# Wider staging of the preloaded operand pieces and interleaving of their load and split with the first pipeline steps

A Trainium2 kernel in raw Bass, reviewed for correctness before it was run.

## The reference

~~~python
import numpy as np
import jax
import jax.numpy as jnp
def _softmax(x, axis=-1):
    return jax.nn.softmax(x, axis=axis)
def _gelu(x):
    return jax.nn.gelu(x, approximate=True)
def _silu(x):
    return jax.nn.silu(x)
def _sigmoid(x):
    return jax.nn.sigmoid(x)
def _layernorm(x, axis=-1, eps=1e-05):
    m = jnp.mean(x, axis=axis, keepdims=True)
    v = jnp.var(x, axis=axis, keepdims=True)
    return (x - m) / jnp.sqrt(v + eps)
def _scatter_add(tgt, idx, src, axis=0):
    return tgt.at[idx].add(src)
def _segment_sum(src, seg, n):
    return jax.ops.segment_sum(src, seg, n)
kernel_name = 'mk_decoder_postln_d1_seqx_r2_b32174'
def setup_inputs(seed: int=0):
    np.random.seed(seed)
    _w = jnp.asarray
    def _rec_inputs():
        import jax
        import jax.numpy as jnp
        _rk = jax.random.key(seed)
        x = -0.0003929 + 0.9999 * jax.random.normal(jax.random.fold_in(_rk, 1), (4, 1024, 512), jnp.float32)
        _lenS = 1024 - jax.random.randint(jax.random.fold_in(_rk, 7), (4,), 0, max(1, 1024 // 4) + 1, jnp.int32)
        _lenS2 = 1024 - jax.random.randint(jax.random.fold_in(_rk, 8), (4,), 0, max(1, 1024 // 4) + 1, jnp.int32)
        _ctx_1024P = jax.random.normal(jax.random.fold_in(_rk, 11), (4, 16, 512), jnp.float32)
        _ctx_1024c = jax.random.dirichlet(jax.random.fold_in(_rk, 511), 0.3 * jnp.ones((16,), jnp.float32), (4, 1024))
        _ctx_1024t = jnp.einsum('bsk,bkd->bsd', _ctx_1024c, _ctx_1024P)
        _ctx_1024t = _ctx_1024t * jax.lax.rsqrt(jnp.mean(jnp.square(_ctx_1024t)) + 1e-12) * 0.953939
        ctx_1024 = 2.81802e-05 + 1.00001 * (_ctx_1024t + 0.3 * jax.random.normal(jax.random.fold_in(_rk, 611), (4, 1024, 512), jnp.float32))
        return (x, ctx_1024)
    x, ctx_1024 = _rec_inputs()
    def _L0_attn_setup():
        import jax, jax.numpy as jnp
        import numpy as np
        N_HEAD = 16
        N_FEAT = 512
        CONTEXT_SIZES = (21, 41)
        HEADS_PER_SCALE = N_HEAD // len(CONTEXT_SIZES)
        MAX_C = max(CONTEXT_SIZES)
        def _chunk(x, c):
            pad = (c - 1) // 2
            T = x.shape[1]
            xp = jnp.pad(x, ((0, 0), (pad, pad), (0, 0)))
            idx = jnp.arange(T)[:, None] + jnp.arange(c)[None, :]
            return xp[:, idx, :]
        key = jax.random.key(seed)
        ks = jax.random.split(key, 7)
        B, T, D = (2, 1024, N_FEAT)
        s = 1.0 / np.sqrt(D)
        return {'query': jax.random.normal(ks[0], (B, T, D), jnp.float32), 'key': jax.random.normal(ks[1], (B, T, D), jnp.float32), 'value': jax.random.normal(ks[2], (B, T, D), jnp.float32), 'W_in': jax.random.normal(ks[3], (D, D), jnp.float32) * s, 'W_attn': jax.random.normal(ks[4], (N_HEAD * MAX_C, D), jnp.float32) * s, 'W_out': jax.random.normal(ks[5], (D, D), jnp.float32) * s, 'scale_weights': jnp.ones((len(CONTEXT_SIZES),), jnp.float32) / len(CONTEXT_SIZES)}
    _L0_attn_all = _L0_attn_setup()
    _L0_attn_in = {k: v for k, v in _L0_attn_all.items() if k in ('key', 'value', 'W_in', 'W_attn', 'W_out', 'scale_weights')}
    del _L0_attn_all
    def _L0_xattn_setup():
        import jax, jax.numpy as jnp
        import numpy as np
        B, L, D = (4, 2048, 512)
        key = jax.random.key(seed)
        k1, k2 = jax.random.split(key)
        Q = jax.random.normal(k1, (B, L, D), dtype=jnp.float32)
        K = jax.random.normal(k2, (B, L, D), dtype=jnp.float32)
        return {'Q': Q, 'K': K}
    _L0_xattn_all = _L0_xattn_setup()
    _L0_xattn_in = {k: v for k, v in _L0_xattn_all.items() if k in ()}
    del _L0_xattn_all
    def _L0_ffn_setup():
        import jax, jax.numpy as jnp
        import numpy as np
        D = 512
        E = 8
        key = jax.random.key(seed)
        ks = jax.random.split(key, 7)
        s = 1.0 / np.sqrt(D)
        x = jax.random.normal(ks[0], (4, 1024, D), dtype=jnp.float32)
        Wg = jax.random.uniform(ks[1], (D, E), minval=-s, maxval=s, dtype=jnp.float32)
        bg = jax.random.uniform(ks[2], (E,), minval=-s, maxval=s, dtype=jnp.float32)
        W1 = jax.random.uniform(ks[3], (E, D, D), minval=-s, maxval=s, dtype=jnp.float32)
        b1 = jax.random.uniform(ks[4], (E, D), minval=-s, maxval=s, dtype=jnp.float32)
        W2 = jax.random.uniform(ks[5], (E, D, D), minval=-s, maxval=s, dtype=jnp.float32)
        b2 = jax.random.uniform(ks[6], (E, D), minval=-s, maxval=s, dtype=jnp.float32)
        return {'x': x, 'Wg': Wg, 'bg': bg, 'W1': W1, 'b1': b1, 'W2': W2, 'b2': b2}
    _L0_ffn_all = _L0_ffn_setup()
    _L0_ffn_in = {k: v for k, v in _L0_ffn_all.items() if k in ('Wg', 'bg', 'W1', 'b1', 'W2', 'b2')}
    del _L0_ffn_all
    return {'x': x, 'ctx_1024': ctx_1024, 'L0_attn_key': _L0_attn_in['key'], 'L0_attn_value': _L0_attn_in['value'], 'L0_attn_W_in': _L0_attn_in['W_in'], 'L0_attn_W_attn': _L0_attn_in['W_attn'], 'L0_attn_W_out': _L0_attn_in['W_out'], 'L0_attn_scale_weights': _L0_attn_in['scale_weights'], 'L0_ffn_Wg': _L0_ffn_in['Wg'], 'L0_ffn_bg': _L0_ffn_in['bg'], 'L0_ffn_W1': _L0_ffn_in['W1'], 'L0_ffn_b1': _L0_ffn_in['b1'], 'L0_ffn_W2': _L0_ffn_in['W2'], 'L0_ffn_b2': _L0_ffn_in['b2']}
def reference(x, ctx_1024, L0_attn_key, L0_attn_value, L0_attn_W_in, L0_attn_W_attn, L0_attn_W_out, L0_attn_scale_weights, L0_ffn_Wg, L0_ffn_bg, L0_ffn_W1, L0_ffn_b1, L0_ffn_W2, L0_ffn_b2):
    import jax
    import jax.numpy as jnp
    def _L0_attn_ref(query, key, value, W_in, W_attn, W_out, scale_weights):
        import jax, jax.numpy as jnp
        import numpy as np
        N_HEAD = 16
        N_FEAT = 512
        CONTEXT_SIZES = (21, 41)
        HEADS_PER_SCALE = N_HEAD // len(CONTEXT_SIZES)
        MAX_C = max(CONTEXT_SIZES)
        def _chunk(x, c):
            pad = (c - 1) // 2
            T = x.shape[1]
            xp = jnp.pad(x, ((0, 0), (pad, pad), (0, 0)))
            idx = jnp.arange(T)[:, None] + jnp.arange(c)[None, :]
            return xp[:, idx, :]
        B, T, D = query.shape
        x = jnp.einsum('btd,ed->bte', query, W_in)
        attn = jnp.einsum('btd,ed->bte', jax.nn.relu(x), W_attn)
        sw = jax.nn.softmax(scale_weights)
        out = jnp.zeros_like(query)
        for i, c in enumerate(CONTEXT_SIZES):
            sh = i * HEADS_PER_SCALE
            eh = sh + HEADS_PER_SCALE
            w = attn[:, :, sh * c:eh * c].reshape(B, T, HEADS_PER_SCALE, c)
            w = jax.nn.softmax(w, axis=-1)
            hd = D // HEADS_PER_SCALE
            xc = _chunk(x, c).reshape(B, T, c, HEADS_PER_SCALE, hd)
            out_i = jnp.einsum('bthc,btchd->bthd', w, xc).reshape(B, T, D)
            out = out + sw[i] * out_i
        return jnp.einsum('btd,ed->bte', out, W_out)
    def _L0_xattn_ref(Q, K):
        import jax, jax.numpy as jnp
        import numpy as np
        B, L, D = (4, 2048, 512)
        scores = jnp.einsum('btd,bsd->bts', K, K)
        Lq = Q.shape[1]
        mask = jnp.tril(jnp.ones((Lq, Lq), dtype=scores.dtype))
        scores = scores * mask[None, :, :]
        Q_proj = jnp.einsum('bts,bsd->btd', scores, Q)
        return Q + Q_proj
    def _L0_ffn_ref(x, Wg, bg, W1, b1, W2, b2):
        import jax, jax.numpy as jnp
        import numpy as np
        D = 512
        E = 8
        N, T, d = x.shape
        x_flat = x.reshape(N * T, d)
        logits = x_flat @ Wg + bg
        probs = jax.nn.softmax(logits, axis=-1)
        assignments = jnp.argmax(probs, axis=-1)
        h = jnp.einsum('nd,edh->neh', x_flat, W1) + b1[None]
        h = jax.nn.gelu(h, approximate=False)
        eo = jnp.einsum('neh,ehd->ned', h, W2) + b2[None]
        selected = jnp.take_along_axis(eo, assignments[:, None, None], axis=1)[:, 0, :]
        w = jnp.take_along_axis(probs, assignments[:, None], axis=1)
        out = (w * selected).reshape(N, T, d)
        return out
    x = _layernorm(x + _L0_attn_ref(x, L0_attn_key, L0_attn_value, L0_attn_W_in, L0_attn_W_attn, L0_attn_W_out, L0_attn_scale_weights), axis=-1)
    x = _layernorm(x + _L0_xattn_ref(x, ctx_1024), axis=-1)
    x = _layernorm(x + _L0_ffn_ref(x, L0_ffn_Wg, L0_ffn_bg, L0_ffn_W1, L0_ffn_b1, L0_ffn_W2, L0_ffn_b2), axis=-1)
    return x
_drawn_inputs = setup_inputs
def setup_inputs(seed=0):
    import zlib
    import numpy as np
    out = dict(_drawn_inputs(seed))
    spreads = {'L0_attn_scale_weights': (0.5, 0.6)}
    factors = {'L0_ffn_bg': 5.442, 'L0_ffn_b1': 24.482, 'L0_ffn_b2': 8.0}
    for name, (base, spread) in spreads.items():
        noise = np.random.default_rng([zlib.crc32(name.encode()), seed]).standard_normal(out[name].shape)
        drawn = base * np.exp(spread * noise) if base else spread * noise
        out[name] = jnp.asarray(drawn.astype(out[name].dtype))
    for name, factor in factors.items():
        out[name] = (out[name] * factor).astype(out[name].dtype)
    return out
~~~

## The kernel before

This version passed the check below.

Parts that the change does not touch are left out, as marked.

~~~python
from contextlib import ExitStack
import numpy as np
import concourse.bass as bass
from concourse import mybir
F32 = mybir.dt.float32
F16 = mybir.dt.float16
I32 = mybir.dt.int32
ALU = mybir.AluOpType
ACT = mybir.ActivationFunctionType
AX = mybir.AxisListType.X
P = 128
EPS = 1e-5
WEIGHT_SCALE = 64.0
SCORE_SCALE = 1.0 / 16.0
RING = 3
def decoder_layer(nc, x, xT, ctxT, winT, wattnT, woutT, scale_w, wg, bg, w1, b1, w2, b2, out):
    B, T, D = x.shape
    E = wg.shape[1]
    NT = T // P
    DC = D // P
    NTOK = B * T
    SIZES = (21, 41)
    HEADS = 8
    HD = D // HEADS
    C0, C1 = SIZES
    L0, L1 = HEADS * C0, HEADS * C1
    NL = L0 + L1
    L1_AT = HEADS * C1
    assert wattnT.shape[1] == 2 * HEADS * C1 and NT == 8 and DC == 4
    SIDE = 32
    BAND = P + 2 * SIDE
    SHIFT = SIDE - (C1 - 1) // 2
    BROW = HEADS * BAND
    SKEW = BROW + 1
    REGION = NTOK + P
    SLOTS = 5
    GROUPS = -(-(NTOK // P + E - 1) // SLOTS)
    PAGES = GROUPS * SLOTS
    TROW = 8
    assert SLOTS < TROW
    TAB = (GROUPS + 1) * TROW
    ROWS = E * REGION + P
    ROWLEN = D + 4
    NO_TOKEN = 2 * NTOK
    skew_dram = nc.dram_tensor("skew_dram", (2, P * SKEW), F32, kind="Internal").ap()
    sorted_dram = nc.dram_tensor("sorted_dram", (ROWS, ROWLEN), F32, kind="Internal").ap()
    wsplit_dram = nc.dram_tensor("wsplit_dram", (E, DC, P, 4 * D), F16, kind="Internal").ap()
# ... lines 48 to 50 left out
    with ctx:
        def sb(name, shape, dt, stack=ctx):
            return stack.enter_context(nc.sbuf_tensor(name, shape, dt))
        def sem(name):
            return ctx.enter_context(nc.semaphore(name))
        banks = [ctx.enter_context(nc.psum_tensor(f"bank{i}", [P, 512], F32)) for i in range(8)]
        EXPERT = DC * 4 * D
        W_AT = (nc.sbuf_top - 2 * E * EXPERT) // 32 * 32
        ws = nc.alloc_sbuf_tensor_at("ws", [P, E * EXPERT], F16, offset=W_AT)
        EARLY_E = 2
        early_in = sem("early_in")
        late_in = sem("late_in")
        def load_expert(eng, e):
            o = (E - 1 - e) * EXPERT
            eng.dma_start(ws[:, o:o + EXPERT].rearrange("p (c n) -> p c n", c=DC),
                          wsplit_dram[e, :, :, :].rearrange("c p n -> p c n")).then_inc(early_in if e < EARLY_E else late_in, 16)
        ident = sb("ident", [P, P], F32)
        ident16 = sb("ident16", [P, P], F16)
# ... lines 69 to 77 left out
        with mix:
# ... lines 79 to 87 left out
            XT = mb("XT", [P, 2, 4, DC, P], F16)
            KT = mb("KT", [P, 2, DC, T], F16)
# ... lines 90 to 110 left out
            NBLK = NT * (NT + 1) // 2
            PT = mb("PT", [P, 2, NBLK * P], F16)
# ... lines 113 to 134 left out
            karr = mb("karr", [P, TAB], F32)
            passed = stage[:, :, :].rearrange("p a n -> p (a n)")[:, 0:2 * TAB * E].rearrange("p (k n e) -> p k n e", k=2, e=E)
            tabf = kstage[:, 0:2, 0:TAB]
            first_early = W_AT + 2 * (E - EARLY_E) * EXPERT
            assert nc.sbuf_base <= first_early, (nc.sbuf_base, first_early)
            passed_wait = sem("passed_wait")
            consts = sem("consts")
            consts_in = sem("consts_in")
            zero_out = sem("zero_out")
            stage_in = [sem("stage_in0"), sem("stage_in1")]
            split_h = sem("split_h")
            split_l = sem("split_l")
            xt_in = sem("xt_in")
            kt_in = sem("kt_in")
            xt_h = sem("xt_h")
            xt_l = sem("xt_l")
            kt_h = sem("kt_h")
            kt_l = sem("kt_l")
            e_in = [sem("e_in0"), sem("e_in1")]
# ... lines 154 to 186 left out
            dve_chain = sem("dve_chain")
            pool_chain = sem("pool_chain")
            rlog_done = sem("rlog_done")
            rexp_done = sem("rexp_done")
            onehot_done = sem("onehot_done")
            slot_done = sem("slot_done")
            rows_out = [sem(f"rows_out{i}") for i in range(4)]
            tables_done = sem("tables_done")
            pads_out = sem("pads_out")
            KT_tiles = KT[:, :, :, :].rearrange("p k c (j t) -> p k j c t", t=P)
            def w_piece(src, buf, c, cols):
                return ("w", src, buf[:, 0, c:c + 2, :], buf[:, 1, c:c + 2, :], c, cols)
            def t_piece(src, buf, tile_, slot_):
                return ("t", src, buf[:, 0, slot_, :, :], buf[:, 1, slot_, :, :], tile_, None)
            WIN = [w_piece(winT, win, c, ((0, 0, D),)) for c in range(0, DC, 2)]
            WATTN = [w_piece(wattnT, wattn, c, ((0, 0, L0), (L1_AT, L0, L1))) for c in range(0, DC, 2)]
            WOUT = [w_piece(woutT, wout, c, ((0, 0, D),)) for c in range(0, DC, 2)]
            XLEAD = 3
            pieces = WIN + [t_piece(xT, XT, i, i) for i in range(XLEAD)] + WATTN + WOUT + \
                [t_piece(ctxT, KT_tiles, i, i) for i in range(NT)]
            X0_SPLIT = len(WIN) + 1
            WATTN_SPLIT = len(WIN) + XLEAD + len(WATTN)
            slot_level = [0, 0]
            piece_level = []
            for n, p in enumerate(pieces):
                slot_level[n % 2] += 16 * (len(p[5]) if p[0] == "w" else 1)
                piece_level.append(slot_level[n % 2])
            def staged(n):
                p = pieces[n]
                if p[0] == "t":
                    return stage[:, n % 2, 0:DC * P].rearrange("p (c t) -> p c t", c=DC), 1.0
                w = sum(x[2] for x in p[5])
                return stage[:, n % 2, 0:2 * w].rearrange("p (c n) -> p c n", c=2), WEIGHT_SCALE
            TAIL = 5
            BACK, MIX, GATE, ROUTE = 2, 3, 4, 5
            def tile(s, b, phase, lag=0):
                i = s - lag
                if phase == "last":
                    return (i, b) if 0 <= i < NT else None
                if i >= 0:
                    return i, b
                return (i + NT, b - 1) if phase == "loop" else None
# ... lines 229 to 241 left out
            CHAIN_PER = {"dve": 152, "pool": 8, "none": 0}
# ... lines 243 to 288 left out
            SCORE_WIDTHS = [(512, 512), (384, 512), (256, 512), (128, 512), (256, 256), (128, 256), (256,), (128,)]
# ... lines 290 to 293 left out
            BAND_ITEMS = [("own", h, 4) for h in range(0, HEADS, 4)] + [("sides", j, min(4, HEADS + 1 - j)) for j in range(0, HEADS + 1, 4)]
            EARLY = 3
# ... lines 296 to 320 left out
            BLK = [sum(NT - jj for jj in range(j)) for j in range(NT)]
# ... lines 322 to 330 left out
            xit = xit_bank[:, :].bitcast(F16).rearrange("p (k c t) -> p k c t", k=2, c=DC)
            outT = outT_bank[:, :].rearrange("p (c t) -> p c t", c=DC)
            assert E == 2 * B and NT == 2 * DC
            w1_rows = w1.rearrange("e d n -> (e d) n")
            w2_rows = w2.rearrange("e d n -> (e d) n")
            block = mix.enter_context(nc.Block())
            @block.sync
            def _(sp):
                chain.update(n=0, base=0, who="none")
                sp.dma_start(sw_sb[:, :], scale_w.rearrange("(a n) -> a n", a=1).broadcast_to([P, 2])).then_inc(consts_in, 16)
                sp.dma_start(bg_sb[:, :], bg.rearrange("(a n) -> a n", a=1).broadcast_to([P, E])).then_inc(consts_in, 16)
                sp.dma_start(wg_sb[:, :, :], wg.rearrange("(c p) e -> p c e", p=P)).then_inc(consts_in, 16)
                for n, (kind, src, _, _, c, cols) in enumerate(pieces):
                    if n >= 2:
                        sp.wait_ge(split_l, n - 1)
                    dst, _ = staged(n)
                    if kind == "t":
                        sp.dma_start(dst, src[0, :, c * P:(c + 1) * P].rearrange("(c p) t -> p c t", p=P)).then_inc(stage_in[n % 2], 16)
                    else:
                        for s0, d0, k in cols:
                            sp.dma_start(dst[:, :, d0:d0 + k],
                                         src[c * P:(c + 2) * P, s0:s0 + k].rearrange("(c p) n -> p c n", p=P)
                                         ).then_inc(stage_in[n % 2], 16)
                sp.wait_ge(consts, 1)
                for k in range(2):
                    sp.dma_start(skew_dram[k, :].rearrange("(p n) -> p n", p=P), band[:, k, 0:SKEW]).then_inc(zero_out, 16)
                sp.dma_start(sorted_dram[E * REGION:ROWS, :], zrow[:, :]).then_inc(zero_out, 16)
                sp.wait_ge(zero_out, 48)
                sp.wait_ge(split_l, len(pieces))
                x_rows = x.rearrange("b t d -> (b t) d")
                xT_rows = xT.rearrange("b d t -> (b d) t")
                ctxT_rows = ctxT.rearrange("b d t -> (b d) t")
                def step(s, b, phase):
                    if t := tile(s, b, phase):
                        i, tb = t
                        ahead = i + XLEAD
                        rows = (b if ahead < NT else (b + 1) % B) * D
                        if phase == "loop" or s > 0:
# ... lines 369 to 380 left out
                            sp.wait_ge(e_l, at(b, s - 1))
                        alone(sp)
                        row = (b * 2 + s // DC) * D + (s % DC) * P
                        for k, w_rows in enumerate((w1_rows, w2_rows)):
                            sp.dma_start(stage[:, s % 2, k * D:(k + 1) * D], w_rows[bass.ds(row, P), :]).then_inc(e_in[s % 2], 16)
                        if phase == "loop" or i >= 4:
                            sp.wait_ge(y1_done, at(b, i - 3))
                            alone(sp)
                        sp.dma_start(xrow[:, i % 4, :], x_rows[bass.ds(b * T + i * P, P), :]).then_inc(x_in[i % 4], 16)
                        sp.wait_ge(wsum_done, at(b, i + 1))
                        alone(sp)
                        if phase == "loop" or i >= 2:
                            sp.wait_ge(band_in[i % 2], dma_at(b, i - 2, 2))
                        alone(sp)
                        rows = skew_dram[i % 2, :].rearrange("(t n) -> t n", n=SKEW)[:, 0:BROW]
                        sp.dma_start(rows.rearrange("t (h n) -> t h n", h=HEADS)[:, :, SHIFT:SHIFT + C1],
                                     wwin[:, i % 2, :, :]).then_inc(skew_out[i % 2], 16)
                        sp.wait_ge(skew_out[i % 2], dma_at(b, i, 2))
                        alone(sp)
# ... lines 400 to 412 left out
                        load_expert(sp, s - NT)
                steps(sp, step)
                sp.wait_ge(xt_in, 16 * B * NT)
                sp.wait_ge(kt_in, 16 * (B * NT - MIX))
            @block.scalar
            def _(act):
                chain.update(n=0, base=0, who="none")
                for s_ in (xih_done, rth_done, exp_done, oth_done, y1h_done, ring_h, rexp_done, xt_h, kt_h, e_h):
                    act.sem_inc(s_, 1)
                for n, p in enumerate(pieces):
                    act.wait_ge(stage_in[n % 2], piece_level[n])
                    src, scale = staged(n)
                    nc.scalar.activation(p[2], src, ACT.Copy, scale=scale).then_inc(split_h, 1)
                act.wait_ge(dve_chain, 2)
                nc.scalar.activation(sw_tmp[:, 2:4], sw_tmp[:, 0:2], ACT.Exp).then_inc(rexp_done, 1)
                def high(s, b, phase, kind, n, dst, src, scale):
                    act.wait_ge(ring_full, ring.done(phase, s, b, kind, n))
                    nc.scalar.activation(dst, src, ACT.Copy, scale=scale).then_inc(ring_h, 1)
                def step(s, b, phase):
                    def bands(lo, hi_):
                        for n in range(lo, hi_):
                            src, hi, _ = band_views(n, ring_bank(phase, s, "band", n))
# ... lines 435 to 438 left out
                    if front:
                        act.wait_ge(xi_ready, at(b, s + 1))
                        nc.scalar.activation(xi[:, s % 4, 0, :], xi_bank[:, :], ACT.Copy,
                                             scale=1.0 / WEIGHT_SCALE).then_inc(xih_done, 1)
                    if back:
                        bands(EARLY, len(BAND_ITEMS))
                    if t := tile(s, b, phase, ROUTE):
                        act.wait_ge(rlog_done, at(t[1], t[0] + 1))
                        nc.scalar.activation(rexp[:, :], less_top[:, :], ACT.Exp).then_inc(rexp_done, 1)
                    if t := tile(s, b, phase, MIX):
# ... lines 449 to 451 left out
                    if back:
                        act.wait_ge(outT_ready, at(back[1], back[0] + 1))
                        nc.scalar.activation(oT[:, 0, :, :], outT, ACT.Copy).then_inc(oth_done, 1)
                    if front:
                        act.wait_ge(xit_ready, at(b, s + 1))
                        nc.scalar.activation(rT[:, 0, :, :], xit[:, 0, :, :], ACT.Relu).then_inc(rth_done, 1)
                        act.wait_ge(xt_in, b * (16 * NT) + 16 * (s + 1))
                        nc.scalar.activation(XT[:, 0, (s + XLEAD) % 4, :, :], xstage[:, :, :], ACT.Copy).then_inc(xt_h, 1)
                        if t := tile(s, b, phase, MIX):
                            act.wait_ge(kt_in, t[1] * (16 * NT) + 16 * (t[0] + 1))
                            nc.scalar.activation(KT_tiles[:, 0, t[0], :, :], kstage[:, :, :], ACT.Copy).then_inc(kt_h, 1)
                        act.wait_ge(e_in[s % 2], b * (16 * NT) + 32 * (s // 2 + 1))
                        if phase == "loop" or s >= 2:
                            act.wait_ge(e_out[s % 2], dma_at(b, s - 2, 2))
                        nc.scalar.activation(ehalf[:, s % 2, 0, :], stage[:, s % 2, :], ACT.Copy, scale=WEIGHT_SCALE).then_inc(e_h, 1)
                        act.wait_ge(lsub_done, at(b, s + 1, 2))
                        nc.scalar.activation(ee[:, :], ee[:, :], ACT.Exp, scale=1.0 / WEIGHT_SCALE).then_inc(exp_done, 1)
                    if back:
                        i, tb = back
                        act.wait_ge(y1_done, at(tb, i + 1))
                        nc.scalar.activation(y1s[:, i, 0, :], y1[:, i % 4, :], ACT.Copy).then_inc(y1h_done, 1)
                steps(act, step)
            @block.tensor
            def _(pe):
                chain.update(n=0, base=0, who="none")
                def split_product(dst, stat, mov, chunks, first=True, last=True):
                    n = 0
                    for c in range(chunks):
# ... lines 480 to 487 left out
                def step(s, b, phase):
# ... lines 489 to 511 left out
                    if front:
                        if phase == "first" and s < XLEAD:
                            pe.wait_ge(split_l, X0_SPLIT + s)
                        else:
                            pe.wait_ge(xt_l, at(b, s - XLEAD + 1))
                        if phase == "loop" or s > 0:
                            pe.wait_ge(xil_done, at(b, s))
# ... lines 519 to 533 left out
                    if mixed:
                        j = mixed[0]
                        if phase == "first":
                            pe.wait_ge(split_l, len(pieces))
                        else:
                            pe.wait_ge(kt_l, at(mixed[1] - 1, NT))
# ... lines 540 to 544 left out
                    if back:
                        i, tb = back
                        pe.wait_ge(ring_done, ring.done(phase, s, b, "band", len(BAND_ITEMS) - 1))
                        pe.wait_ge(xc_done, at(tb, i + 1))
                        if phase != "first" or i > 0:
# ... lines 550 to 578 left out
                    if front:
                        pe.wait_ge(rt_done, at(b, s + 1))
                        if phase == "first" and s == 0:
                            pe.wait_ge(split_l, WATTN_SPLIT)
                        else:
                            pe.wait_ge(lsub_done, at(b, s, 2))
                        split_product(logit_bank[:, 0:NL], lambda a, c: rT[:, a, c, :],
                                      lambda m, c: wattn[:, m, c, :], DC).then_inc(logits_ready, 1)
                    if gate:
                        pe.wait_ge(ring_done, ring.done(phase, s, b, "y2T", 0))
                        bank = acquire("gate", 0)
                        for c in range(DC):
                            ins = nc.tensor.matmul(bank[:, 0:E], yT[:, c, :], wg_sb[:, c, :], start=(c == 0), stop=(c == DC - 1))
                        ins.then_inc(ring_full, 1)
                    if back:
                        i, tb = back
                        pe.wait_ge(otl_done, at(tb, i + 1))
                        prods.before(pe, z_done, 1, phase, s, b, "wout")
                        split_product(prod_bank[:, :], lambda a, c: oT[:, a, c, :],
                                      lambda m, c: wout[:, m, c, :], DC).then_inc(prod_ready, 1)
                pe.wait_ge(consts_in, 48)
                steps(pe, step)
            @block.gpsimd
            def _(pool):
                chain.update(n=0, base=0, who="pool")
                for s_ in (wsum_done, rstd_done, masked, xt_l, kt_l):
# ... lines 605 to 630 left out
                def step(s, b, phase):
                    front, back, mixed, route = (tile(s, b, phase, lag) for lag in (0, BACK, MIX, ROUTE))
                    def rstd(what):
                        pool.wait_ge(var_done, prods.done(phase, s, b, what))
                        nc.gpsimd.tensor_tensor(st[:, 9:10], st[:, 8:9], half_neg[:, :], ALU.pow).then_inc(rstd_done, 1)
                    if route:
                        i, tb = route
                        pool.wait_ge(slot_done, at(tb, i + 1))
                        alone(pool)
                        nc.gpsimd.indirect_dma_start(out=sorted_dram, out_offset=bass.IndirectOffsetOnAxis(ap=slot[:, i % 4:i % 4 + 1], axis=0),
                                                     in_=yrow[:, i % 4, :], in_offset=None).then_inc(rows_out[i % 4], 16)
                    if mixed:
                        pool.wait_ge(ring_done, ring.done(phase, s, b, "scores", 0))
# ... lines 644 to 652 left out
                    if front:
                        pool.wait_ge(xt_h, at(b, s + 1))
                        nc.gpsimd.tensor_tensor(XT[:, 1, (s + XLEAD) % 4, :, :], xstage[:, :, :], XT[:, 0, (s + XLEAD) % 4, :, :],
                                                ALU.subtract).then_inc(xt_l, 1)
                        if t := tile(s, b, phase, MIX):
                            pool.wait_ge(kt_h, at(t[1], t[0] + 1))
                            nc.gpsimd.tensor_tensor(KT_tiles[:, 1, t[0], :, :], kstage[:, :, :], KT_tiles[:, 0, t[0], :, :],
                                                    ALU.subtract).then_inc(kt_l, 1)
                        i = s
                        pool.wait_ge(inv_done, at(b, i + 1))
# ... lines 663 to 674 left out
                for e in range(E):
                    nc.gpsimd.indirect_dma_start(out=sorted_dram, out_offset=bass.IndirectOffsetOnAxis(ap=pad_idx[:, e:e + 1], axis=0),
                                                 in_=zrow[:, :], in_offset=None).then_inc(pads_out, 16)
                pool.wait_ge(pads_out, 16 * E)
                for i in range(4):
                    pool.wait_ge(rows_out[i], 16 * (B * NT // 4))
            @block.vector
            def _(dve):
                chain.update(n=0, base=0, who="dve")
                for s_ in (xil_done, xc_done, rt_done, lsub_done, inv_done, otl_done, z_done, var_done, y1_done, y1l_done,
                           y2_done, ring_done, rlog_done, onehot_done, slot_done, e_l):
                    dve.sem_inc(s_, 1)
                def link(ins, own=False):
                    linked(dve, dve_chain, ins, own)
                for n, p in enumerate(pieces):
                    dve.wait_ge(split_h, n + 1)
                    src, scale = staged(n)
                    nc.vector.scalar_tensor_tensor(out=p[3], in0=src, scalar=scale, in1=p[2], op0=ALU.mult,
                                                   op1=ALU.subtract).then_inc(split_l, 1)
                    if n == 0:
                        dve.wait_ge(consts_in, 48)
                        link(nc.vector.reduce_max(st[:, 0:1], sw_sb[:, :], axis=AX))
                        link(nc.vector.tensor_scalar(sw_tmp[:, 0:2], sw_sb[:, :], st[:, 0:1], None, ALU.subtract))
                dve.wait_ge(rexp_done, 2)
                link(nc.vector.reduce_sum(st[:, 1:2], sw_tmp[:, 2:4], axis=AX))
                link(nc.vector.reciprocal(st[:, 2:3], st[:, 1:2]))
                link(nc.vector.tensor_scalar(sw_sb[:, :], sw_tmp[:, 2:4], st[:, 2:3], None, ALU.mult))
                dve.wait_ge(consts, 4)
                def step(s, b, phase):
                    front, back = tile(s, b, phase), tile(s, b, phase, BACK)
                    mixed, gate, route = (tile(s, b, phase, lag) for lag in (MIX, GATE, ROUTE))
                    def bands(lo, hi_):
                        for n in range(lo, hi_):
                            dve.wait_ge(ring_h, splits.done(phase, s, b, "band", n))
                            src, hi, low = band_views(n, ring_bank(phase, s, "band", n))
                            nc.vector.tensor_tensor(low, src, hi, ALU.subtract).then_inc(ring_done, 1)
                    def normed(what, eps, to):
                        dve.wait_ge(z_done, prods.done(phase, s, b, what))
                        link(nc.vector.bn_stats(st[:, 0:6], z[:, :]), own=True)
                        link(nc.vector.bn_aggr(st[:, 6:8], st[:, 0:6]))
                        nc.vector.tensor_scalar(st[:, 8:9], st[:, 7:8], eps, None, ALU.add).then_inc(var_done, 1)
                        dve.wait_ge(rstd_done, prods.done(phase, s, b, what))
                        return nc.vector.tensor_scalar(to, z[:, :], st[:, 6:7], st[:, 9:10], ALU.subtract, ALU.mult)
# ... lines 718 to 731 left out
                    if route:
                        dve.wait_ge(ring_done, ring.all_before(phase, s, b))
                        link(nc.vector.reduce_max(rmin[:, :], lg[:, :], axis=AX))
                        nc.vector.tensor_scalar(less_top[:, :], lg[:, :], rmin[:, :], None, ALU.subtract).then_inc(rlog_done, 1)
                        dve.wait_ge(rlog_done, at(route[1], route[0] + 1))
                        link(nc.vector.scalar_tensor_tensor(out=rkey[:, :], in0=less_top[:, :], scalar=0.0, in1=e_less[:, :],
                                                            op0=ALU.is_equal, op1=ALU.mult))
                        link(nc.vector.tensor_reduce(rmin[:, :], rkey[:, :], AX, ALU.min))
                        nc.vector.tensor_scalar(onehot[:, :], e_less[:, :], rmin[:, :], None, ALU.is_equal).then_inc(onehot_done, 1)
                    if back:
                        bands(0, EARLY)
                    if front:
                        dve.wait_ge(xih_done, at(b, s + 1))
                        nc.vector.scalar_tensor_tensor(out=xi[:, s % 4, 1, :], in0=xi_bank[:, :], scalar=1.0 / WEIGHT_SCALE,
                                                       in1=xi[:, s % 4, 0, :], op0=ALU.mult, op1=ALU.subtract).then_inc(xil_done, 1)
                    if back:
                        bands(EARLY, len(BAND_ITEMS))
# ... lines 749 to 766 left out
                    if mixed:
                        for n, (c0, w) in enumerate(score_pieces(mixed[0])):
                            dve.wait_ge(ring_h, splits.done(phase, s, b, "scores", n))
                            o = BLK[mixed[0]] * P + c0
                            nc.vector.scalar_tensor_tensor(out=PT[:, 1, o:o + w], in0=ring_bank(phase, s, "scores", n)[:, 0:w],
                                                           scalar=SCORE_SCALE, in1=PT[:, 0, o:o + w],
                                                           op0=ALU.mult, op1=ALU.subtract).then_inc(ring_done, 1)
                    if back:
                        dve.wait_ge(oth_done, at(back[1], back[0] + 1))
                        nc.vector.tensor_tensor(oT[:, 1, :, :], outT, oT[:, 0, :, :], ALU.subtract).then_inc(otl_done, 1)
                    if front:
                        dve.wait_ge(rth_done, at(b, s + 1))
                        nc.vector.scalar_tensor_tensor(out=rT[:, 1, :, :], in0=rT[:, 0, :, :], scalar=0.0, in1=xit[:, 1, :, :],
                                                       op0=ALU.is_gt, op1=ALU.mult).then_inc(rt_done, 1)
                    if mixed:
                        i, tb = mixed
                        dve.wait_ge(prod_ready, prods.done(phase, s, b, "mix"))
                        nc.vector.scalar_tensor_tensor(out=z[:, :], in0=prod_bank[:, :], scalar=0.5 / SCORE_SCALE, in1=y1[:, i % 4, :],
                                                       op0=ALU.mult, op1=ALU.add).then_inc(z_done, 1)
                        if phase != "first" or i >= 4:
                            dve.wait_ge(rows_out[i % 4], dma_at(tb, i - 4, 4))
                        normed("mix", EPS / 4, yrow[:, i % 4, 0:D]).then_inc(y2_done, 1)
                    if front:
# ... lines 790 to 798 left out
                        for k in range(2):
                            nc.vector.tensor_tensor(es[k], ls[k], mx[:, k, :].unsqueeze(2).broadcast_to([P, HEADS, SIZES[k]]),
                                                    ALU.subtract).then_inc(lsub_done, 1)
                    if gate:
                        dve.wait_ge(ring_full, ring.done(phase, s, b, "gate", 0))
                        nc.vector.tensor_tensor(lg[:, :], ring_bank(phase, s, "gate", 0)[:, 0:E], bg_sb[:, :], ALU.add).then_inc(ring_done, 1)
                    if front:
                        dve.wait_ge(e_h, at(b, s + 1))
                        nc.vector.scalar_tensor_tensor(out=ehalf[:, s % 2, 1, :], in0=stage[:, s % 2, :], scalar=WEIGHT_SCALE,
                                                       in1=ehalf[:, s % 2, 0, :], op0=ALU.mult, op1=ALU.subtract).then_inc(e_l, 1)
                        dve.wait_ge(exp_done, at(b, s + 1))
                        for k in range(2):
                            link(nc.vector.reduce_sum(sm[:, k, :], es[k], axis=AX))
                        link(nc.vector.reciprocal(sm[:, :, :], sm[:, :, :]))
                        nc.vector.tensor_tensor(sm[:, :, :], sm[:, :, :], sw_sb[:, :].unsqueeze(2).broadcast_to([P, 2, HEADS]),
                                                ALU.mult).then_inc(inv_done, 1)
                    if back:
                        i, tb = back
                        dve.wait_ge(prod_ready, prods.done(phase, s, b, "wout"))
                        dve.wait_ge(x_in[i % 4], dma_at(tb, i, 4))
                        if mixed:
                            dve.wait_ge(y2_done, at(mixed[1], mixed[0] + 1))
                        nc.vector.scalar_tensor_tensor(out=z[:, :], in0=prod_bank[:, :], scalar=1.0 / WEIGHT_SCALE, in1=xrow[:, i % 4, :],
                                                       op0=ALU.mult, op1=ALU.add).then_inc(z_done, 1)
                        normed("wout", EPS, y1[:, i % 4, :]).then_inc(y1_done, 1)
                        dve.wait_ge(y1_done, at(tb, i + 1))
                        dve.wait_ge(y1h_done, at(tb, i + 1))
                        nc.vector.tensor_tensor(y1s[:, i, 1, :], y1[:, i % 4, :], y1s[:, i, 0, :], ALU.subtract).then_inc(y1l_done, 1)
                steps(dve, step)
                dve.wait_ge(ring_done, ring.done("last", NT + TAIL - 1, B - 1, "rank", 0))
# ... lines 829 to 853 left out
                link(nc.vector.scalar_tensor_tensor(out=tabf[:, 0, :], in0=karr[:, :], scalar=float(P), in1=tabf[:, 1, :],
                                                    op0=ALU.mult, op1=ALU.add))
                nc.vector.tensor_scalar(row_tab[:, :], tabf[:, 0, :], float(E * REGION), None, ALU.min).then_inc(tables_done, 1)
                dve.wait_ge(tables_done, 1)
            mix.pop_all().close()
        ffn = ExitStack()
        with ffn:
# ... lines 861 to 894 left out
            F_PER = SLOTS * 4
            block = ffn.enter_context(nc.Block())
            @block.sync
            def _(sp):
# ... lines 899 to 904 left out
                for dst, src in ((b1s, b1), (b2s, b2)):
                    sp.dma_start(dst[:, :], src.rearrange("(a e) n -> a (e n)", a=1).broadcast_to([P, E * D])).then_inc(bias_in, 16)
                for e in range(EARLY_E, E):
                    load_expert(sp, e)
# ... lines 909 to 916 left out
            @block.scalar
            def _(act):
                def pT_high(k, u):
                    act.wait_ge(pT_ready, k + 1)
                    nc.scalar.activation(pT[:, u, 0, :], pT_banks[u][:, :], ACT.Copy).then_inc(pTh_done, 1)
                def gelu(k):
                    act.wait_ge(hpre_done, k + 1)
                    nc.scalar.activation(hact[:, :], hpre[:, :], ACT.Gelu).then_inc(gelu_done, 1)
                pT_high(0, 0)
                pT_high(1, 1)
                gelu(0)
                with act.Fori(0, GROUPS) as g:
                    for u in range(SLOTS):
                        k = g * SLOTS + u
                        pT_high(g * SLOTS + (u + 2), (u + 2) % SLOTS)
                        act.wait_ge(hT_ready, k + 1)
                        nc.scalar.activation(hT[:, 0, :], hT_bank[:, :], ACT.Copy).then_inc(hTh_done, 1)
                        gelu(g * SLOTS + (u + 1))
            @block.tensor
            def _(pe):
                def transposes(bank, src, signal):
                    for c in range(DC):
                        ins = nc.tensor.transpose(bank[:, c * P:(c + 1) * P], src[:, c * P:(c + 1) * P], ident[:, :])
                    ins.then_inc(signal, 1)
                def product(bank, stat, w, col):
# ... lines 942 to 947 left out
                    return ins
                def first(k, u, col, need):
                    pe.wait_ge(late_in, need)
                    alone(pe)
# ... lines 952 to 964 left out
                with pe.Fori(0, GROUPS) as g:
                    cols = table_row(mybir.EngineType.PE, weight_tab, g, 0, (E - 1) * EXPERT)
                    needs = table_row(mybir.EngineType.PE, need_tab, g, 1, 16 * E + 1)
                    for u in range(SLOTS):
                        v = (u + 2) % SLOTS
                        pe.wait_ge(page_in[v], g * 16 + (16 if u + 2 < SLOTS else 32))
                        pe.wait_ge(pTl_done, g * SLOTS + (u + 2))
                        transposes(pT_banks[v], page[:, v, :], pT_ready)
# ... lines 973 to 975 left out
                        pe.wait_ge(hTl_done, g * SLOTS + (u + 1))
                        product(o_bank, lambda a, c: hT[:, a, c * P:(c + 1) * P], 1, cols[u]).then_inc(o_ready, 1)
            @block.gpsimd
            def _(pool):
# ... lines 980 to 991 left out
            def _(dve):
                dve.wait_ge(bias_in, 32)
                def pT_low(k, u):
                    dve.wait_ge(pTh_done, k + 1)
                    nc.vector.tensor_tensor(pT[:, u, 1, :], pT_banks[u][:, :], pT[:, u, 0, :], ALU.subtract).then_inc(pTl_done, 1)
                def hidden(k, col):
                    dve.wait_ge(h_ready, k + 1)
                    nc.vector.scalar_tensor_tensor(out=hpre[:, :], in0=h_bank[:, :], scalar=1.0 / WEIGHT_SCALE,
                                                   in1=b1s[:, bass.ds(col, D)], op0=ALU.mult, op1=ALU.add).then_inc(hpre_done, 1)
                pT_low(0, 0)
                pT_low(1, 1)
                cols = table_row(mybir.EngineType.DVE, bias_tab, 0, 0, (E - 1) * D)
                hidden(0, cols[0])
                with dve.Fori(0, GROUPS) as g:
# ... lines 1006 to 1013 left out
                    def finish(g, u):
                        dve.wait_ge(frstd_done, g * SLOTS + (u + 1))
                        nc.vector.tensor_scalar(page[:, u, 0:D], z3[:, :], st3[:, 6:7], st3[:, 9:10], ALU.subtract, ALU.mult).then_inc(y3_done, 1)
                        dve.wait_ge(y3_done, g * SLOTS + (u + 1))
                    for u in range(SLOTS):
                        pT_low(g * SLOTS + (u + 2), (u + 2) % SLOTS)
                        dve.wait_ge(hTh_done, g * SLOTS + (u + 1))
                        nc.vector.tensor_tensor(hT[:, 1, :], hT_bank[:, :], hT[:, 0, :], ALU.subtract).then_inc(hTl_done, 1)
                        if u > 0:
                            finish(g, u - 1)
                        hidden(g * SLOTS + (u + 1), cols[u + 1])
                        dve.wait_ge(o_ready, g * SLOTS + (u + 1))
                        nc.vector.scalar_tensor_tensor(out=t2[:, :], in0=o_bank[:, :], scalar=1.0 / WEIGHT_SCALE,
                                                       in1=b2s[:, bass.ds(cols[u], D)], op0=ALU.mult, op1=ALU.add).then_inc(o_read, 1)
                        dve.wait_ge(o_read, g * SLOTS + (u + 1))
                        link(nc.vector.scalar_tensor_tensor(out=z3[:, :], in0=t2[:, :], scalar=page[:, u, D:D + 1],
# ... lines 1030 to 1037 left out
def kernel(**inputs):
# ... lines 1039 to 1060 left out
    for name, v in given.items():
        v = _np.ascontiguousarray(v)
        arrays[f"in_{name}"] = v
        args.append(nc.dram_tensor(f"in_{name}", v.shape, _mybir.dt.from_np(v.dtype), kind="ExternalInput").ap())
    args.append(nc.dram_tensor("out", a["x"].shape, _mybir.dt.from_np(_np.dtype("float32")), kind="ExternalOutput").ap())
# ... lines 1066 to 1069 left out
~~~

## The change

The kernel splits its weights and the first batch's transposed inputs into fp16 high and low halves before the pipeline starts. This version gives the preload six staging slots instead of two by borrowing four from `PT`, which is idle until the first score tile. It then cuts the pieces into four groups. Only the group the first step needs is processed up front, and the output weights and context tiles are loaded and split inside the first three steps, so start-up overlaps useful work.

~~~diff
--- before.py
+++ after.py
@@ -140,9 +140,9 @@
             passed_wait = sem("passed_wait")
             consts = sem("consts")
             consts_in = sem("consts_in")
             zero_out = sem("zero_out")
-            stage_in = [sem("stage_in0"), sem("stage_in1")]
+            stage_in = [sem(f"stage_in{i}") for i in range(6)]
             split_h = sem("split_h")
             split_l = sem("split_l")
             xt_in = sem("xt_in")
             kt_in = sem("kt_in")
@@ -192,8 +192,10 @@
             slot_done = sem("slot_done")
             rows_out = [sem(f"rows_out{i}") for i in range(4)]
             tables_done = sem("tables_done")
             pads_out = sem("pads_out")
+            PT_stage = PT[:, :, :].rearrange("p k n -> p (k n)").bitcast(F32)
+            STAGES = 6
             KT_tiles = KT[:, :, :, :].rearrange("p k c (j t) -> p k j c t", t=P)
             def w_piece(src, buf, c, cols):
                 return ("w", src, buf[:, 0, c:c + 2, :], buf[:, 1, c:c + 2, :], c, cols)
             def t_piece(src, buf, tile_, slot_):
@@ -201,23 +203,31 @@
             WIN = [w_piece(winT, win, c, ((0, 0, D),)) for c in range(0, DC, 2)]
             WATTN = [w_piece(wattnT, wattn, c, ((0, 0, L0), (L1_AT, L0, L1))) for c in range(0, DC, 2)]
             WOUT = [w_piece(woutT, wout, c, ((0, 0, D),)) for c in range(0, DC, 2)]
             XLEAD = 3
-            pieces = WIN + [t_piece(xT, XT, i, i) for i in range(XLEAD)] + WATTN + WOUT + \
-                [t_piece(ctxT, KT_tiles, i, i) for i in range(NT)]
+            KTP = [t_piece(ctxT, KT_tiles, i, i) for i in range(NT)]
+            piece_groups = [WIN + [t_piece(xT, XT, i, i) for i in range(XLEAD)] + WATTN,
+                            WOUT + KTP[0:2], KTP[2:5], KTP[5:8]]
+            pieces = sum(piece_groups, [])
+            group_at = [sum(len(g) for g in piece_groups[:k]) for k in range(len(piece_groups) + 1)]
+            assert len(piece_groups) - 1 <= 3
             X0_SPLIT = len(WIN) + 1
             WATTN_SPLIT = len(WIN) + XLEAD + len(WATTN)
-            slot_level = [0, 0]
+            WOUT_SPLIT = group_at[1] + len(WOUT)
+            def piece_slot(n):
+                return n if n < 2 else 2 + (n - 2) % 4
+            slot_level = [0] * STAGES
             piece_level = []
             for n, p in enumerate(pieces):
-                slot_level[n % 2] += 16 * (len(p[5]) if p[0] == "w" else 1)
-                piece_level.append(slot_level[n % 2])
+                slot_level[piece_slot(n)] += 16 * (len(p[5]) if p[0] == "w" else 1)
+                piece_level.append(slot_level[piece_slot(n)])
             def staged(n):
-                p = pieces[n]
+                p, k = pieces[n], piece_slot(n)
+                buf = stage[:, k, :] if k < 2 else PT_stage[:, (k - 2) * 1024:(k - 1) * 1024]
                 if p[0] == "t":
-                    return stage[:, n % 2, 0:DC * P].rearrange("p (c t) -> p c t", c=DC), 1.0
+                    return buf[:, 0:DC * P].rearrange("p (c t) -> p c t", c=DC), 1.0
                 w = sum(x[2] for x in p[5])
-                return stage[:, n % 2, 0:2 * w].rearrange("p (c n) -> p c n", c=2), WEIGHT_SCALE
+                return buf[:, 0:2 * w].rearrange("p (c n) -> p c n", c=2), WEIGHT_SCALE
             TAIL = 5
             BACK, MIX, GATE, ROUTE = 2, 3, 4, 5
             def tile(s, b, phase, lag=0):
                 i = s - lag
@@ -336,28 +346,32 @@
             block = mix.enter_context(nc.Block())
             @block.sync
             def _(sp):
                 chain.update(n=0, base=0, who="none")
-                sp.dma_start(sw_sb[:, :], scale_w.rearrange("(a n) -> a n", a=1).broadcast_to([P, 2])).then_inc(consts_in, 16)
-                sp.dma_start(bg_sb[:, :], bg.rearrange("(a n) -> a n", a=1).broadcast_to([P, E])).then_inc(consts_in, 16)
-                sp.dma_start(wg_sb[:, :, :], wg.rearrange("(c p) e -> p c e", p=P)).then_inc(consts_in, 16)
-                for n, (kind, src, _, _, c, cols) in enumerate(pieces):
-                    if n >= 2:
-                        sp.wait_ge(split_l, n - 1)
-                    dst, _ = staged(n)
-                    if kind == "t":
-                        sp.dma_start(dst, src[0, :, c * P:(c + 1) * P].rearrange("(c p) t -> p c t", p=P)).then_inc(stage_in[n % 2], 16)
-                    else:
-                        for s0, d0, k in cols:
-                            sp.dma_start(dst[:, :, d0:d0 + k],
-                                         src[c * P:(c + 2) * P, s0:s0 + k].rearrange("(c p) n -> p c n", p=P)
-                                         ).then_inc(stage_in[n % 2], 16)
+                def load_pieces(group):
+                    for n in range(group_at[group], group_at[group + 1]):
+                        kind, src, _, _, c, cols = pieces[n]
+                        if n >= STAGES:
+                            sp.wait_ge(split_l, n - 3)
+                        dst, _ = staged(n)
+                        if kind == "t":
+                            sp.dma_start(dst, src[0, :, c * P:(c + 1) * P].rearrange("(c p) t -> p c t", p=P)
+                                         ).then_inc(stage_in[piece_slot(n)], 16)
+                        else:
+                            for s0, d0, k in cols:
+                                sp.dma_start(dst[:, :, d0:d0 + k],
+                                             src[c * P:(c + 2) * P, s0:s0 + k].rearrange("(c p) n -> p c n", p=P)
+                                             ).then_inc(stage_in[piece_slot(n)], 16)
+                        if n == 2:
+                            sp.dma_start(sw_sb[:, :], scale_w.rearrange("(a n) -> a n", a=1).broadcast_to([P, 2])).then_inc(consts_in, 16)
+                            sp.dma_start(bg_sb[:, :], bg.rearrange("(a n) -> a n", a=1).broadcast_to([P, E])).then_inc(consts_in, 16)
+                            sp.dma_start(wg_sb[:, :, :], wg.rearrange("(c p) e -> p c e", p=P)).then_inc(consts_in, 16)
+                load_pieces(0)
                 sp.wait_ge(consts, 1)
                 for k in range(2):
                     sp.dma_start(skew_dram[k, :].rearrange("(p n) -> p n", p=P), band[:, k, 0:SKEW]).then_inc(zero_out, 16)
                 sp.dma_start(sorted_dram[E * REGION:ROWS, :], zrow[:, :]).then_inc(zero_out, 16)
-                sp.wait_ge(zero_out, 48)
-                sp.wait_ge(split_l, len(pieces))
+                sp.wait_ge(split_l, 2)
                 x_rows = x.rearrange("b t d -> (b t) d")
                 xT_rows = xT.rearrange("b d t -> (b d) t")
                 ctxT_rows = ctxT.rearrange("b d t -> (b d) t")
                 def step(s, b, phase):
@@ -386,8 +400,12 @@
                         if phase == "loop" or i >= 4:
                             sp.wait_ge(y1_done, at(b, i - 3))
                             alone(sp)
                         sp.dma_start(xrow[:, i % 4, :], x_rows[bass.ds(b * T + i * P, P), :]).then_inc(x_in[i % 4], 16)
+                        if phase == "first" and s + 1 < len(piece_groups):
+                            load_pieces(s + 1)
+                        if phase == "first" and s == 0:
+                            sp.wait_ge(zero_out, 48)
                         sp.wait_ge(wsum_done, at(b, i + 1))
                         alone(sp)
                         if phase == "loop" or i >= 2:
                             sp.wait_ge(band_in[i % 2], dma_at(b, i - 2, 2))
@@ -418,12 +436,14 @@
             def _(act):
                 chain.update(n=0, base=0, who="none")
                 for s_ in (xih_done, rth_done, exp_done, oth_done, y1h_done, ring_h, rexp_done, xt_h, kt_h, e_h):
                     act.sem_inc(s_, 1)
-                for n, p in enumerate(pieces):
-                    act.wait_ge(stage_in[n % 2], piece_level[n])
-                    src, scale = staged(n)
-                    nc.scalar.activation(p[2], src, ACT.Copy, scale=scale).then_inc(split_h, 1)
+                def split_pieces(group):
+                    for n in range(group_at[group], group_at[group + 1]):
+                        act.wait_ge(stage_in[piece_slot(n)], piece_level[n])
+                        src, scale = staged(n)
+                        nc.scalar.activation(pieces[n][2], src, ACT.Copy, scale=scale).then_inc(split_h, 1)
+                split_pieces(0)
                 act.wait_ge(dve_chain, 2)
                 nc.scalar.activation(sw_tmp[:, 2:4], sw_tmp[:, 0:2], ACT.Exp).then_inc(rexp_done, 1)
                 def high(s, b, phase, kind, n, dst, src, scale):
                     act.wait_ge(ring_full, ring.done(phase, s, b, kind, n))
@@ -465,8 +485,10 @@
                             act.wait_ge(e_out[s % 2], dma_at(b, s - 2, 2))
                         nc.scalar.activation(ehalf[:, s % 2, 0, :], stage[:, s % 2, :], ACT.Copy, scale=WEIGHT_SCALE).then_inc(e_h, 1)
                         act.wait_ge(lsub_done, at(b, s + 1, 2))
                         nc.scalar.activation(ee[:, :], ee[:, :], ACT.Exp, scale=1.0 / WEIGHT_SCALE).then_inc(exp_done, 1)
+                        if phase == "first" and s + 1 < len(piece_groups):
+                            split_pieces(s + 1)
                     if back:
                         i, tb = back
                         act.wait_ge(y1_done, at(tb, i + 1))
                         nc.scalar.activation(y1s[:, i, 0, :], y1[:, i % 4, :], ACT.Copy).then_inc(y1h_done, 1)
@@ -591,8 +613,10 @@
                             ins = nc.tensor.matmul(bank[:, 0:E], yT[:, c, :], wg_sb[:, c, :], start=(c == 0), stop=(c == DC - 1))
                         ins.then_inc(ring_full, 1)
                     if back:
                         i, tb = back
+                        if phase == "first" and i == 0:
+                            pe.wait_ge(split_l, WOUT_SPLIT)
                         pe.wait_ge(otl_done, at(tb, i + 1))
                         prods.before(pe, z_done, 1, phase, s, b, "wout")
                         split_product(prod_bank[:, :], lambda a, c: oT[:, a, c, :],
                                       lambda m, c: wout[:, m, c, :], DC).then_inc(prod_ready, 1)
@@ -685,17 +709,19 @@
                            y2_done, ring_done, rlog_done, onehot_done, slot_done, e_l):
                     dve.sem_inc(s_, 1)
                 def link(ins, own=False):
                     linked(dve, dve_chain, ins, own)
-                for n, p in enumerate(pieces):
-                    dve.wait_ge(split_h, n + 1)
-                    src, scale = staged(n)
-                    nc.vector.scalar_tensor_tensor(out=p[3], in0=src, scalar=scale, in1=p[2], op0=ALU.mult,
-                                                   op1=ALU.subtract).then_inc(split_l, 1)
-                    if n == 0:
-                        dve.wait_ge(consts_in, 48)
-                        link(nc.vector.reduce_max(st[:, 0:1], sw_sb[:, :], axis=AX))
-                        link(nc.vector.tensor_scalar(sw_tmp[:, 0:2], sw_sb[:, :], st[:, 0:1], None, ALU.subtract))
+                def split_pieces(group):
+                    for n in range(group_at[group], group_at[group + 1]):
+                        p = pieces[n]
+                        dve.wait_ge(split_h, n + 1)
+                        src, scale = staged(n)
+                        nc.vector.scalar_tensor_tensor(out=p[3], in0=src, scalar=scale, in1=p[2], op0=ALU.mult,
+                                                       op1=ALU.subtract).then_inc(split_l, 1)
+                split_pieces(0)
+                dve.wait_ge(consts_in, 48)
+                link(nc.vector.reduce_max(st[:, 0:1], sw_sb[:, :], axis=AX))
+                link(nc.vector.tensor_scalar(sw_tmp[:, 0:2], sw_sb[:, :], st[:, 0:1], None, ALU.subtract))
                 dve.wait_ge(rexp_done, 2)
                 link(nc.vector.reduce_sum(st[:, 1:2], sw_tmp[:, 2:4], axis=AX))
                 link(nc.vector.reciprocal(st[:, 2:3], st[:, 1:2]))
                 link(nc.vector.tensor_scalar(sw_sb[:, :], sw_tmp[:, 2:4], st[:, 2:3], None, ALU.mult))
@@ -811,8 +837,10 @@
                             link(nc.vector.reduce_sum(sm[:, k, :], es[k], axis=AX))
                         link(nc.vector.reciprocal(sm[:, :, :], sm[:, :, :]))
                         nc.vector.tensor_tensor(sm[:, :, :], sm[:, :, :], sw_sb[:, :].unsqueeze(2).broadcast_to([P, 2, HEADS]),
                                                 ALU.mult).then_inc(inv_done, 1)
+                        if phase == "first" and s + 1 < len(piece_groups):
+                            split_pieces(s + 1)
                     if back:
                         i, tb = back
                         dve.wait_ge(prod_ready, prods.done(phase, s, b, "wout"))
                         dve.wait_ge(x_in[i % 4], dma_at(tb, i, 4))
~~~

## The check

The check is the build for the chip, then a run in the instruction-level simulator with its race detector on. The run must end, and the outputs must be finite and agree with the reference within bounds. The ways it can end:

A. it passes
B. a data race: two accesses to the same memory (SBUF, PSUM or DRAM) that nothing orders, a PSUM bank conflict among them
C. a semaphore race: a wait that different increments can meet, or an increment or clear that is not ordered with a wait and can change what the wait sees
D. deadlock or hang: instructions wait on each other for ever, whether the build finds the cycle, the simulator stops, or the run times out
E. NaN or inf turns up in an output or on the way
F. wrong values: finite, but they differ from the reference by more than the check allows
G. a read of memory that was never written or still holds another tile's data, or an access out of bounds
H. the build refuses the kernel: no space, an operand or instruction that the hardware rules do not allow, or a check of the builder such as low-precision accumulation
I. the chip stops the program with an error

## The review, before the run

**Least trusted place: `PT` as staging.** `PT` is `[P, 2, 36*128]` F16, which is 4608 F32 per partition. Slots 2 to 5 end at 4096, so they fit.

The first real writes to `PT` are the score splits of step 3 (`MIX = 3`). Before those score matmuls, PE executes `pe.wait_ge(split_l, len(pieces))`, which is 17. ACT writes `PT` only after `ring_full`, and DVE only after `ring_h`. Every staging read by ACT (through `split_h`) and by DVE (through `split_l`) is therefore ordered before the overwrite. GpSimd's mixed-tile work waits on `ring_done` for scores.

**Groups.** They hold 7, 4, 3 and 3 pieces: 0–6, 7–10, 11–13 and 14–16. SP, ACT and DVE all run groups 1 to 3 in first-phase steps 0 to 2 under the same condition, so group 3 is split in step 2, before step 3 needs it.

**Slot reuse.** Slots 0 and 1 hold only pieces 0 and 1. Later pieces use `2 + (n - 2) % 4`, so piece n follows piece n-4. `sp.wait_ge(split_l, n - 3)` requires exactly pieces 0 to n-4 to be done: n=6 needs 3, n=16 needs 13. This is tight and correct.

**`stage_in` levels.** The levels accumulate per slot, with 32 for each two-DMA `WATTN` piece. The next DMA on a slot is issued only after its earlier piece is consumed, so no foreign increment can meet an earlier wait.

**Expert loads into `stage`.** The step 0 and step 1 DMAs overwrite slots 0 and 1. They follow `sp.wait_ge(split_l, 2)`, and loading piece 6 already required 3.

**Deadlock.**
- Group 0 blocks only at n=6, on split 3, whose inputs are already issued. The constant DMAs go out at n=2, before that wait.
- In step 0, SP needs `split_l` from 4 to 7, all from group 0.
- In step 1 it needs 8 to 10, which group 1 supplies, reaching 11.
- In step 2 it needs 11 to 13, and group 2 reaches 14.
- SP issues each group before its `wsum_done` wait. ACT splits after `exp_done` and DVE after `inv_done`, so GpSimd's softmax work does not wait on the new splits.
- PE step 3 needs 17. DVE reaches that in step 2, before its blocking `prod_ready` wait for `wout`.

**Consumers that lost the old SP barrier.**
- `win` and the first XT tiles keep `X0_SPLIT + s`.
- `wattn` keeps `WATTN_SPLIT` = 7, the last piece of group 0.
- `wout` is first read in step 2 and gains `WOUT_SPLIT` = 9, which covers pieces 7 and 8.
- KT keeps the wait for 17. The replacement of KT tile 0 in step 3 follows that step's score copies in ACT's program order.

**`zero_out`.** The wait for 48 moved into step 0, ahead of the first `skew_dram` write and the first band reload. Of step 0's loads, the xstage, expert, xrow and group 1 piece loads precede it. The scatter into `sorted_dram` is in step 5 and depends on a band loaded after that wait.

**Scale-weight softmax.** The two DVE links now come after all of group 0, but they are still the first two increments of `dve_chain`. ACT's `wait_ge(dve_chain, 2)` therefore still means the same thing. `rexp_done` and the link count per batch are unchanged.

**Shapes and dtypes.** WIN and WOUT pieces use 1024 F32, WATTN 992 and tiles 512. Each read covers just what its DMA wrote. The F16 to F32 `bitcast` is on a contiguous row of even length, and dtypes match on both DMA sides. The Trainium skill's SBUF page asks that an operand start at a multiple of its element size; the 4096-byte slot offsets keep that if `PT` itself is aligned.

**Numerics.** The arithmetic and scales of every split are the same as before. The change takes four more semaphores.

**Remaining doubt.** Omitted lines could hold another early user of `PT`, or the builder could reject the widening bitcast. Nothing visible points to either.

Chances: A 88%, B 4%, C 1%, D 2%, E 0.5%, F 1%, G 1%, H 2%, I 0.5%.

Forecast: A

## The result

The version passed the check.

## Which parts matter

Each of these was run through the same check:

- the change without its part at lines 689 to 815 (from `for n, p in enumerate(pieces):`) of the kernel before: deadlocked ("DeadlockException: Deadlock detected! / simulate(): machine quiescent with 57 timeline(s) still parked — deadlock: /   core 0 I-1505: parked on DeviceAcquire { device: Engine { engine: PE, component: WAIT_STAGE }, role: OTHER, parts: DeviceParts { mask: 65535, mode: 0 } }")

## Why

The version passed, and the one partial run decides one place where ordering could fail by blocking.

**Splits that must move into the steps on the vector engine too.** That run kept the rest of the change but left the vector engine's opening loop at line 689 as in the kernel before, without the in-step call. It deadlocked.

In that version the vector engine's opening loop covers all 17 pieces. At n = 7, `dve.wait_ge(split_h, n + 1)` needs 8. The scalar engine's `split_pieces(0)` supplies only 7. Its eighth increment comes from `split_pieces(s + 1)` at the end of its step 0 front work, after `act.wait_ge(lsub_done, at(b, s + 1, 2))`. The vector engine produces those `lsub_done` increments in its own step 0, behind the loop where it is parked. So the vector engine waits for the scalar engine's step 0, and the scalar engine for the vector engine's step 0.

The tool names an instruction at the tensor engine's wait stage and 57 parked timelines. It does not print this cycle; the cycle comes from the code. The full change breaks it: the vector engine's `split_pieces(0)` stops at 7, and group 1 follows after `inv_done`.

**The opening wait on the load queue.** `sp.wait_ge(split_l, len(pieces))` became `sp.wait_ge(split_l, 2)`. Pieces 7 to 16 are now loaded by that queue inside steps 0 to 2, so keeping 17 would make it wait for its own later loads (not run). The value 2 covers what the first expert loads overwrite: `piece_slot` puts only pieces 0 and 1 in `stage`.

**Slot reuse.** From n = 6 on, piece n takes the slot of piece n - 4, and `sp.wait_ge(split_l, n - 3)` means pieces 0 to n - 4 are fully split. `n - 4` would let the load of piece 6 overwrite slot 2 while piece 2 might still be read: a race (not run). The load order also holds: group 1 needs at most 7, group 2 at most 10 of the 11 then available, and group 3 at most 13 of 14.

**`PT` as staging.** It holds 4608 F32 per partition and the slots end at 4096. Its first visible real writes are the step 3 score splits. The tensor engine waits `pe.wait_ge(split_l, len(pieces))` before those scores, and the writes wait on `ring_full` and `ring_h`. Piece 16 is split in step 2, so 17 is reachable there.

**`wout`.** Pieces 7 and 8 are now split in step 0, and the first read in step 2 waits `pe.wait_ge(split_l, WOUT_SPLIT)`, which is 9. Whether the vector engine's program order and `otl_done` would have been enough without this wait is not run.

**Zero fill.** `sp.wait_ge(zero_out, 48)` now stands in step 0 before the first visible window write into `skew_dram`. Dropping the wait was not run.

**Not settled.** Only one part was left out in a run. The slot wait, the `PT` reuse, `WOUT_SPLIT` and the moved `zero_out` wait rest on the printed lines and on the whole version passing with the race detector on.

## On a chip

The pass says nothing about speed, so whether the overlap shortens start-up on a chip is open; no run shown timed it. The DMA page of the Trainium skill says only the full 16 of a completion increment means that all data has landed, and the code keeps to this by waiting for whole per-slot levels and giving a slot no new load before its earlier piece is split.

## The review in hindsight

The forecast was right. The deciding step was counting the four groups of 7, 4, 3 and 3 against each `split_l` wait of the load queue, then placing the splits in code order: "ACT splits after `exp_done` and DVE after `inv_done`". The partial run confirms that the vector engine's splits must move into the steps, because with its loop left up front the kernel deadlocks; it does not test their exact place within a step.

The review did not spell out that the scalar and vector splits must move together, nor that the old wait for all 17 pieces on the load queue would now block on itself. It did say that the three engines run the groups under the same condition, which is the property the partial run breaks. It ranked `PT` staging as least trusted, while the only failing run shown concerns the split schedule. That is a matter of emphasis, and the review worked both places out.

The doubt whether the builder would accept the widening `bitcast` is closed by the pass.

## What to carry to other kernels

When work from a prologue is moved into pipeline steps, move it on every engine whose prologue part would otherwise wait for an increment that now lies behind its own later work. The partial run deadlocked, and by the code the engine left with the full prologue loop waits for an increment that now lies behind its own later work. For each wait in the old prologue, count how many increments can arrive without any work that lies behind that wait. For DMA slots that are used again, count in full completion increments, since the skill's DMA page says a smaller value does not tell which bytes have landed, and check that a later load on the same semaphore is issued only after the counted increments have been waited for, since otherwise its increments could fill the count.
